# A change to a kernel

A Trainium2 kernel in Tile for eight cores. Each change is traced through the code before it is run; then its result is given, and at the end why.

## The inputs

From the reference program:

~~~python
kernel_name = 'mk_hybrid_d1_jaxref_r8_85569f'
~~~

The reference program's inputs, by name, type and shape, before any split over the cores:

~~~text
L0_attn_a_hidden_states: bfloat16 [2, 1024, 512]
L0_attn_a_Wq: bfloat16 [512, 512]
L0_attn_a_Wc: bfloat16 [512, 64]
L0_attn_a_Wk: bfloat16 [64, 512]
L0_attn_a_Wv: bfloat16 [64, 512]
L0_attn_a_Wo: bfloat16 [512, 512]
L0_attn_b_w_attn: bfloat16 [512, 1536]
L0_attn_b_b_attn: bfloat16 [1536]
L0_attn_b_w_proj: bfloat16 [512, 512]
L0_attn_b_b_proj: bfloat16 [512]
L0_ffn_lora_A: bfloat16 [8, 16, 512]
L0_ffn_lora_B: bfloat16 [8, 512, 16]
L0_ffn_W: bfloat16 [512, 512]
L0_ffn_bias: bfloat16 [512]
L0_ffn_lora_weights: bfloat16 [8]
~~~

## The kernel

This version passes the check below. Lines that stand in the diff are not repeated here, as marked.

~~~python
import math
import ml_dtypes
import numpy as np
import concourse.bass as bass
import concourse.tile as tile
from concourse import mybir
from concourse.libnrt import PhysicalAddress, get_dma_mask_from_physical, logical_to_physical_core_id
BF = mybir.dt.bfloat16
F32 = mybir.dt.float32
HF = mybir.dt.float16
ALU = mybir.AluOpType
ACTF = mybir.ActivationFunctionType
POOL = mybir.EngineType.Pool
NODE = 128
# ... lines 15 to 20 stand in the diff
    return logical_to_physical_core_id(lg, par, trn_type="TRN2")
def _engines(ps, dsts, per):
    taken, out = 0, []
    for pd in dsts:
        free = get_dma_mask_from_physical(ps, pd) & ~taken
        mine = [e for e in range(16) if free >> e & 1][:per]
        assert len(mine) == per, (ps, pd, hex(free))
        m = sum(1 << e for e in mine)
        taken |= m
        out.append(m)
    return out
def _bf(a):
    return np.asarray(a, np.float32).astype(ml_dtypes.bfloat16)
def _tables():
    pos = np.arange(1024, dtype=np.float32)
    inv = (1.0 / np.float32(10000.0) ** (np.arange(0, 16, 2, dtype=np.float32) / np.float32(16))).astype(np.float32)
    fr = inv[:, None] * pos[None, :]
    cos16 = np.cos(np.concatenate([fr, fr], 0)).astype(np.float32)
    sin16 = np.sin(np.concatenate([fr, fr], 0)).astype(np.float32)
    sin16[:8] *= -1.0
    cos = np.tile(cos16, (8, 1))
    sin = np.tile(sin16, (8, 1))
    base = np.float32(2 ** (-2 ** (-(math.log2(32) - 3))))
    slopes = (base ** np.arange(1, 33, dtype=np.float32)).astype(np.float32)
    s16 = slopes * np.float32(16)
# ... lines 46 to 74 stand in the diff
        self.i = {k.replace("L0_", ""): v for k, v in ins.items()}
    def sb(self, shape, dt, name):
        return self.pool.tile(shape, dt, name=name)
    def ms(self, shape, dt):
# ... lines 79 to 117 stand in the diff
        self.wo = sb([128, 4, 512], BF, "wo")
        self.wp = sb([128, 4, 512], BF, "wp")
        self.w = sb([128, 4, 512], BF, "w")
        self.la = sb([128, 512], BF, "la")
        self.lb = sb([128, 4, 8, 16], BF, "lb")
# ... lines 123 to 134 stand in the diff
            S.dma_start(out=self.lb[:, o], in_=I["ffn_lora_B"][:, 128 * o:128 * o + 128, :].rearrange("n p r -> p n r"))
# ... lines 136 to 154 stand in the diff
        ident = self.ident if dt == BF else self.ident_h[:]
        for k in range(4):
            nc.tensor.transpose(ps[:, k, :], xn[:, 128 * k:128 * k + 128], ident)
        if eng == "act":
            nc.scalar.copy(out=dst, in_=ps[:])
        else:
            nc.vector.tensor_copy(out=dst, in_=ps[:])
    def ln_pre(self, h):
        nc = self.nc
        st = self.wk_pool.tile([128, 4, 6], F32, name="st", tag="st")
        mv = self.wk_pool.tile([128, 4, 2], F32, name="mv", tag="mv")
        rs = self.wk_pool.tile([128, 4], F32, name="rs", tag="rs")
        for half in range(2):
            for j in (2 * half, 2 * half + 1):
# ... lines 169 to 212 stand in the diff
            self.nc.vector.tensor_scalar(out=self.kza[:, i, 512 * h:512 * h + 512], in0=self.kc_a[h][:], scalar1=self.hm[:, i:i + 1],
                                         scalar2=None, op0=ALU.mult)
    def v_a(self, h):
        nc = self.nc
        ps = self.ms([128, 4, 128], F32)
# ... lines 218 to 235 stand in the diff
        self.weff = self.sb([128, 4, 512], BF, "weff")
        lw32 = self.sb([128, 1], F32, "lw32")
        nc.vector.tensor_scalar(out=lw32[:], in0=self.lw[:], scalar1=2.0, scalar2=None, op0=ALU.mult)
        ps = self.ms([128, 512], BF)
# ... lines 240 to 282 stand in the diff
        sc = u["sc"] = self.sc()
        n = 128 * (u["t0"] + u["nt"] - u["qs"])
        u["n"], u["W"] = n, 128 * u["nt"]
        flat = sc[:].rearrange("p a b -> p (a b)")
        for i, h in enumerate(u["hs"]):
# ... lines 288 to 322 stand in the diff
        if u["last"]:
            self.norm(u)
    def norm(self, u):
        nc = self.nc
# ... lines 327 to 333 stand in the diff
        nc.vector.tensor_tensor(out=dst, in0=pv[:, :, 0:16].rearrange("p (j h) d -> p j h d", h=nh),
                                in1=rc.rearrange("p (j h o) -> p j h o", h=nh, o=1).broadcast_to([128, nt, nh, 16]), op=ALU.mult)
    def att_out(self, ph, c):
        nc = self.nc
        t0, nt = CHUNKS[c]
        ps = self.ms([128, 4, 128], BF)
        for j in range(nt):
            nc.tensor.transpose(ps[:, j, :], self.at[ph][:, t0 + j].rearrange("p h d -> p (h d)"), self.ident)
        nc.vector.tensor_copy(out=self.atT[ph][:, t0:t0 + nt, :], in_=ps[:, 0:nt, :])
        self.send_tiles(ph, c)
    def arms(self):
        for arm in self.tc.SwitchCoreId([POOL], n=4 * NODE):
            r = arm.logical % 8
            base = (arm.logical - r) % NODE
            par = arm.node_id_4 & 1
            yield arm, r, [_phys(base + j, par) for j in range(8)]
    def tr(self, src, dst, pd, m, sem):
        pa = PhysicalAddress.from_phys(pd)
        return bass.RemoteDMATransfer(dma_engine_mask=m, src=src, dst=bass.Dst(dst, rid=pa.rid, pnc=pa.pnc, write_sem=sem.sem))
    def send_tiles(self, ph, c):
        t0, nt = CHUNKS[c]
        sem, recv = self.sem[ph][c], self.a2[ph][c]
        for arm, r, ps in self.arms():
            own = [ps[r // 4 * 4 + (t0 + j) % 4] for j in range(nt)]
            ms = _engines(arm.pa.phys, own, 16 // nt)
            self.cc.remote_dma_fused([self.tr(self.atT[ph][:, t0 + j, :], recv[:, r % 4, :], own[j], ms[j], sem) for j in range(nt)])
            if r % 4 in [(t0 + j) % 4 for j in range(nt)]:
                self.cc.wait_inc(sem, 4 * (16 // nt), acquire=[recv[:]])
    def send_ln(self, c):
        t0, nt = CHUNKS[c]
        sem = self.sem["g"][c]
        for arm, r, ps in self.arms():
            if r % 4 in [(t0 + j) % 4 for j in range(nt)]:
                dst = [ps[r // 4 * 4 + j] for j in range(4)]
                ms = _engines(arm.pa.phys, dst, 4)
                t = 4 * (t0 // 4) + r % 4
                self.cc.remote_dma_fused([self.tr(self.l2o[c][:], self.l2[c][:, t - t0], dst[j], ms[j], sem) for j in range(4)])
        self.cc.wait_inc(sem, 4 * nt, acquire=[self.l2[c][:]])
    def send_out(self, c):
        t0, nt = CHUNKS[c]
        sem = self.sem["o"][c]
        recv = self.fin[c]
        for arm, r, ps in self.arms():
            if r % 4 in [(t0 + j) % 4 for j in range(nt)]:
                m = _engines(arm.pa.phys, [ps[0]], 8)
                j = r % 4 - t0 % 4
                self.cc.remote_dma_fused([self.tr(self.x4[c][:], recv[:, r // 4, j], ps[0], m[0], sem)])
            if r == 0:
                self.cc.wait_inc(sem, 2 * nt * 8, acquire=[recv[:]])
    def store(self, c):
        t0, nt = CHUNKS[c]
        for b in range(2):
            self.nc.sync.dma_start(out=self.out[b, 128 * t0:128 * (t0 + nt), :].rearrange("(t p) d -> p t d", p=128),
                                   in_=self.fin[c][:, b])
    def ln_tile(self, x, name):
        nc = self.nc
        st = self.wk_pool.tile([128, 6], F32, name="st1", tag="st1")
        mv = self.wk_pool.tile([128, 2], F32, name="mv1", tag="mv1")
        rs = self.wk_pool.tile([128, 1], F32, name="rs1", tag="rs1")
        nc.vector.bn_stats(out=st[:], in_=x[:])
        nc.vector.bn_aggr(out=mv[:], in_=st[:])
        nc.vector.tensor_scalar(out=mv[:, 1:2], in0=mv[:, 1:2], scalar1=EPS, scalar2=None, op0=ALU.add)
        nc.gpsimd.tensor_tensor(out=rs[:], in0=mv[:, 1:2], in1=self.mhalf[:], op=ALU.pow)
# ... lines 397 to 431 stand in the diff
        n = 128 * nt
# ... lines 433 to 477 stand in the diff
            tc.sbuf_pool(name="sb", bufs=1) as self.pool,
            tc.sbuf_pool(name="wkp", bufs=2) as self.wk_pool,
            tc.tile_pool(name="ps", bufs=1, space=bass.MemoryType.PSUM) as self.psum,
        ):
# ... lines 482 to 488 stand in the diff
            self.qa = sb([128, 1024], HF, "qa")
            self.kza = sb([128, 8, 1024], HF, "kza")
            self.va = sb([128, 8, 8, 17], BF, "va")
            self.vb = sb([128, 8, 8, 17], BF, "vb")
            self.qb = sb([128, 2, 1024], BF, "qb")
            self.kzb = sb([128, 8, 1024], BF, "kzb")
            self.kc_a = {}
            self.at = {p: sb([128, 8, 8, 16], BF, "at" + p) for p in "ab"}
            self.atT = {p: sb([128, 8, 128], BF, "atT" + p) for p in "ab"}
            self.a2 = {p: [sb([128, 4, 128], BF, f"a2{p}{c}") for c in range(3)] for p in "ab"}
            self.l2o = [sb([128, 4, 128], BF, f"l2o{c}") for c in range(3)]
            self.l2 = [sb([128, nt, 4, 128], BF, f"l2_{c}") for c, (_, nt) in enumerate(CHUNKS)]
            self.x2 = [sb([128, 512], F32, f"x2_{c}") for c in range(3)]
            self.x4 = [sb([128, 512], BF, f"x4_{c}") for c in range(3)]
# ... lines 503 to 518 stand in the diff
                self.sem = {"a": s[0:3], "b": s[3:6], "g": s[6:9], "o": s[9:12]}
# ... lines 520 to 597 stand in the diff
    Kern(tc, ins, outs).run()
~~~

## The check

Each version is built for the chip and then run in the instruction-level simulator with its race detector on. The run must end, and the outputs must be finite and agree with the reference within bounds. A version can fail by a data race, a semaphore race, a deadlock, NaN or inf, wrong values, a read of memory that it has not written, or a refusal by the build. The simulator fills memory that was never written with NaN and refuses most reads of bytes that still belong to an earlier tile. Tile gives a tile its slot at its first write; tiles of one tag take their slots in the order in which the code first writes them, while other ready work may be reordered; a deadlock over slots is found when the kernel is built.

## Change 1, to the kernel above

~~~diff
--- before.py
+++ after.py
@@ -15,6 +15,8 @@
 EPS = 1e-5
 CHUNKS = [(0, 4), (4, 2), (6, 2)]
 SHIFT_A = 60.0
+SHIFT_B = 50.0
+RATE = 1.1
 def input_shard_spec():
     return {}
 def _phys(lg, par):
@@ -46,29 +48,21 @@
     s1 = _bf(s16).astype(np.float32)
     s2 = _bf(s16 - s1).astype(np.float32)
     ph, pl = np.floor(pos / 32) * 32, pos % 32
-    augq = np.zeros((4, 128, 2, 1024), np.float32)
-    augk = np.zeros((4, 128, 2, 1024), np.float32)
+    qrow = np.stack([np.ones_like(pos)] * 3 + [ph, pl, ph, pl, np.zeros_like(pos)])
+    krow = np.zeros((4, 8, 8, 1024), np.float32)
     for g in range(4):
-        for grp in range(2):
-            for i in range(4):
-                h = 8 * g + 4 * grp + i
-                r = 32 * i + 16
-                for j, s in enumerate((s1[h], s2[h])):
-                    augq[g, r + 2 * j:r + 2 * j + 2, grp] = s
-                    augk[g, r + 2 * j, grp], augk[g, r + 2 * j + 1, grp] = ph, pl
-                    augq[g, r + 4 + 2 * j, grp], augq[g, r + 5 + 2 * j, grp] = ph, pl
-                    augk[g, r + 4 + 2 * j:r + 6 + 2 * j, grp] = -s
-    ident = np.eye(128, dtype=np.float32)
-    neg = np.where(np.arange(128)[:, None] > np.arange(128)[None, :], -1e30, 0.0)
-    row0 = np.zeros((128, 512), np.float32)
-    row0[0] = 1.0
-    cb = np.concatenate([ident, neg, row0], 1)
-    hm = np.zeros((128, 12), np.float32)
+        for i in range(8):
+            h = 8 * g + i
+            t = (s1[h].astype(np.float64) + s2[h].astype(np.float64)) * pos
+            for j in range(3):
+                krow[g, j, i] = _bf(t).astype(np.float32)
+                t = t - krow[g, j, i]
+            krow[g, 3:5, i] = -s1[h]
+            krow[g, 5:7, i] = -s2[h]
+    hm = np.zeros((128, 8), np.float32)
     for h in range(8):
         hm[16 * h:16 * h + 16, h] = 1.0
-    for i in range(4):
-        hm[32 * i:32 * i + 32, 8 + i] = 1.0
-    return cos, sin, _bf(augq), _bf(augk), _bf(cb), hm
+    return cos.astype(np.float16), sin.astype(np.float16), _bf(qrow), _bf(krow), _bf(np.eye(128)), hm
 class Kern:
     def __init__(self, tc, ins, outs):
         self.tc, self.nc, self.ins, self.out = tc, tc.nc, ins, outs[0]
@@ -79,39 +73,43 @@
         return self.psum.tile(shape, dt, name="ms", tag="ms", bufs=2)
     def load(self):
         nc, I = self.nc, self.i
-        cos, sin, augq, augk, cb, hm = _tables()
+        cos, sin, qrow, krow, ident, hm = _tables()
         t = {n: nc.inline_tensor(a, name="tb_" + n) for n, a in
-             dict(cos=cos, sin=sin, augq=augq, augk=augk, cb=cb, hm=hm).items()}
+             dict(cos=cos, sin=sin, qrow=qrow, krow=krow, ident=ident, hm=hm).items()}
         sb = self.sb
-        pid = nc.sync.partition_id()
-        g, b = pid % 4, pid // 4
-        xr = I["attn_a_hidden_states"][:, :, :].rearrange("b (t p) d -> p (b t) d", p=128)
+        S, A = nc.sync, nc.scalar
         self.xt = sb([128, 8, 512], BF, "xt")
-        self.cb = sb([128, 768], BF, "cb")
-        self.hm = sb([128, 12], F32, "hm")
+        self.id_t = sb([128, 128], BF, "ident")
+        self.hm = sb([128, 8], F32, "hm")
         self.wq = sb([128, 4, 128], BF, "wq")
         self.wqr = sb([128, 4, 8, 2, 8], BF, "wqr")
         self.wc = sb([128, 4, 128], BF, "wc")
         self.wk = sb([128, 128], BF, "wk")
         self.wkr = sb([128, 8, 2, 8], BF, "wkr")
         self.wv = sb([128, 128], BF, "wv")
-        self.cos = sb([128, 1024], F32, "cos")
-        self.sin = sb([128, 1024], F32, "sin")
-        nc.vector.memset(self.wc[:], 0.0)
-        nc.vector.memset(self.wk[:], 0.0)
-        nc.vector.memset(self.wv[:], 0.0)
-        S, A = nc.sync, nc.scalar
-        A.dma_start(out=self.cb[:], in_=t["cb"][:, :])
+        self.cos = sb([128, 1024], HF, "cos")
+        self.sin = sb([128, 1024], HF, "sin")
+        self.ident = self.id_t[:]
+        for w in (self.wc, self.wk, self.wv):
+            nc.vector.memset(w[:], 0.0)
+        for grp in range(2):
+            lo = 64 * (1 - grp)
+            nc.gpsimd.memset(self.qb[lo:lo + 64, grp, :], 0.0)
+            nc.gpsimd.memset(self.kzb[lo:lo + 64, 4 * grp:4 * grp + 4, :].rearrange("p a c -> p (a c)"), 0.0)
+        A.dma_start(out=self.id_t[:], in_=t["ident"][:, :])
         A.dma_start(out=self.wc[:, :, 0:64], in_=I["attn_a_Wc"][:, :].rearrange("(k p) c -> p k c", p=128))
-        A.dma_start(out=self.hm[:], in_=t["hm"][:, :])
         A.dma_start(out=self.cos[:], in_=t["cos"][:, :])
         A.dma_start(out=self.sin[:], in_=t["sin"][:, :])
+        A.dma_start(out=self.hm[:], in_=t["hm"][:, :])
+        pid = S.partition_id()
+        g, b = pid % 4, pid // 4
+        xr = I["attn_a_hidden_states"][:, :, :].rearrange("b (t p) d -> p (b t) d", p=128)
+        cols = bass.ds(g * 128, 128)
         for i in range(2):
             S.dma_start(out=self.xt[:, 2 * i:2 * i + 2, :], in_=xr[:, bass.ds(b * 8 + 2 * i, 2), :])
-        cols = bass.ds(g * 128, 128)
         S.dma_start(out=self.wk[0:64, :], in_=I["attn_a_Wk"][:, cols])
+        S.dma_start(out=self.wq[:], in_=I["attn_a_Wq"][:, cols].rearrange("(k p) c -> p k c", p=128))
         S.dma_start(out=self.wv[0:64, :], in_=I["attn_a_Wv"][:, cols])
-        S.dma_start(out=self.wq[:], in_=I["attn_a_Wq"][:, cols].rearrange("(k p) c -> p k c", p=128))
         for i in range(2, 4):
             S.dma_start(out=self.xt[:, 2 * i:2 * i + 2, :], in_=xr[:, bass.ds(b * 8 + 2 * i, 2), :])
         self.xo = sb([128, 2, 512], BF, "xo")
@@ -123,12 +121,8 @@
         self.lw = sb([128, 1], BF, "lw")
         self.br = sb([128, 2, 512], BF, "br")
         self.wat = sb([128, 4, 3, 128], BF, "wat")
-        self.bat = sb([1, 3, 128], BF, "bat")
-        self.augq = sb([128, 2, 1024], BF, "augq")
-        self.augk = sb([128, 2, 1024], BF, "augk")
-        nc.gpsimd.memset(self.br[:], 0.0)
-        for s in range(2):
-            S.dma_start(out=self.xo[:, s:s + 1, :], in_=xr[:, bass.ds(b * 8 + 4 * s + g, 1), :])
+        self.bqk = sb([128, 2], BF, "bqk")
+        self.bv = sb([128, 128], BF, "bv")
         S.dma_start(out=self.w[:], in_=I["ffn_W"][:, :].rearrange("(o p) d -> p o d", p=128))
         S.dma_start(out=self.la[:], in_=I["ffn_lora_A"][:, :, :].rearrange("n r d -> (n r) d"))
         for o in range(4):
@@ -136,19 +130,33 @@
         for n in range(8):
             S.dma_start(out=self.lw[16 * n:16 * n + 16, :],
                         in_=I["ffn_lora_weights"][n:n + 1].rearrange("(a b) -> a b", b=1).broadcast_to([16, 1]))
-        S.dma_start(out=self.br[0:1, 0, :], in_=I["ffn_bias"][:].rearrange("(a d) -> a d", a=1))
-        S.dma_start(out=self.br[0:1, 1, :], in_=I["attn_b_b_proj"][:].rearrange("(a d) -> a d", a=1))
+        for s in range(2):
+            S.dma_start(out=self.xo[:, s:s + 1, :], in_=xr[:, bass.ds(b * 8 + 4 * s + g, 1), :])
         S.dma_start(out=self.wo[:], in_=I["attn_a_Wo"][:, :].rearrange("(k p) c -> p k c", p=128))
+        S.dma_start(out=self.br[:, 0, :], in_=I["ffn_bias"][:].rearrange("(a d) -> a d", a=1).broadcast_to([128, 512]))
+        S.dma_start(out=self.br[:, 1, :], in_=I["attn_b_b_proj"][:].rearrange("(a d) -> a d", a=1).broadcast_to([128, 512]))
         war = I["attn_b_w_attn"][:, :].rearrange("(k p) (s c) -> p k s c", p=128, s=3)
-        for s in range(3):
+        for s in (1, 0, 2):
             S.dma_start(out=self.wat[:, :, s, :], in_=war[:, :, s, cols])
-        S.dma_start(out=self.bat[:], in_=I["attn_b_b_attn"][:].rearrange("(a s c) -> a s c", a=1, s=3)[:, :, cols])
-        S.dma_start(out=self.augq[:], in_=t["augq"][bass.ds(g, 1), :, :, :].rearrange("o p a c -> (o p) a c"))
-        S.dma_start(out=self.augk[:], in_=t["augk"][bass.ds(g, 1), :, :, :].rearrange("o p a c -> (o p) a c"))
+        ba = I["attn_b_b_attn"][:].rearrange("(s c o) -> s c o", s=3, o=1)
+        for s in range(2):
+            S.dma_start(out=self.bqk[:, s:s + 1], in_=ba[s, cols, :])
+        S.dma_start(out=self.bv[:], in_=I["attn_b_b_attn"][:].rearrange("(s a c) -> s a c", s=3, a=1)[2, :, cols].broadcast_to([128, 128]))
+        for grp in range(2):
+            lo = 64 * (1 - grp)
+            S.dma_start(out=self.qb[lo:lo + 8, grp, :], in_=t["qrow"][:, :])
+            S.dma_start(out=self.kzb[lo:lo + 8, 4 * grp:4 * grp + 4, :],
+                        in_=t["krow"][bass.ds(g, 1), :, 4 * grp:4 * grp + 4, :].rearrange("o p a c -> (o p) a c"))
         S.dma_start(out=self.wp[:], in_=I["attn_b_w_proj"][:, :].rearrange("(k p) c -> p k c", p=128))
-        self.ident = self.cb[:, 0:128]
-        self.neg = self.cb[:, 128:256]
-        self.row0 = self.cb[:, 256:768]
+    def clear(self):
+        G = self.nc.gpsimd
+        G.memset(self.va[:].rearrange("p a b c -> p (a b) c")[:, :, 16:17], 1.0)
+        G.memset(self.vb[:].rearrange("p a b c -> p (a b) c")[:, :, 16:17], 1.0)
+        for c in (1, 2):
+            G.memset(self.a2["a"][c][:], 0.0)
+            G.memset(self.a2["b"][c][:], 0.0)
+        for f in self.fin:
+            G.memset(f[:].rearrange("p a b c -> p (a b c)"), 0.0)
     def transpose_out(self, xn, dst, eng, dt=BF):
         nc = self.nc
         ps = self.ms([128, 4, 128], dt)
@@ -169,44 +177,64 @@
                 nc.vector.bn_stats(out=st[:, j, :], in_=self.xt[:, 4 * h + j, :])
                 nc.vector.bn_aggr(out=mv[:, j, :], in_=st[:, j, :])
             sl = slice(2 * half, 2 * half + 2)
-            nc.scalar.activation(out=rs[:, sl], in_=mv[:, sl, 1], func=ACTF.Ln, bias=self.eps[:])
-            nc.scalar.activation(out=rs[:, sl], in_=rs[:, sl], func=ACTF.Exp, scale=-0.5)
+            if h == 0:
+                nc.scalar.activation(out=rs[:, sl], in_=mv[:, sl, 1], func=ACTF.Ln, bias=self.eps[:])
+                nc.scalar.activation(out=rs[:, sl], in_=rs[:, sl], func=ACTF.Exp, scale=-0.5)
+            else:
+                nc.vector.tensor_scalar(out=rs[:, sl], in0=mv[:, sl, 1], scalar1=EPS, scalar2=None, op0=ALU.add)
+                nc.gpsimd.tensor_tensor(out=rs[:, sl], in0=rs[:, sl], in1=self.mhalf[:].broadcast_to([128, 2]), op=ALU.pow)
+        yield 2
         for j in range(4):
             xn = self.wk_pool.tile([128, 512], HF, name="xn", tag="xn")
             nc.vector.tensor_scalar(out=xn[:], in0=self.xt[:, 4 * h + j, :], scalar1=mv[:, j, 0:1], scalar2=rs[:, j:j + 1],
                                     op0=ALU.subtract, op1=ALU.mult)
             t = 4 * h + j
-            self.transpose_out(xn, self.lnT[:, :, 128 * t:128 * t + 128], "act", HF)
+            self.transpose_out(xn, self.lnT[:, :, 128 * t:128 * t + 128], "act" if h == 0 else "dve", HF)
+            yield 1
+    def evac(self, out, in_, h):
+        if h == 0:
+            self.nc.scalar.copy(out=out, in_=in_)
+        else:
+            self.nc.vector.tensor_copy(out=out, in_=in_)
     def lat(self, h):
         nc = self.nc
         ps = self.ms([128, 512], F32)
         for k in range(4):
             nc.tensor.matmul(ps[:], lhsT=self.wc[:, k, :], rhs=self.lnT[:, k, 512 * h:512 * h + 512], start=k == 0, stop=k == 3)
-        nc.scalar.copy(out=self.latT[:, 512 * h:512 * h + 512], in_=ps[:])
-    def rope(self, ps, dst, h):
+            if k < 3:
+                yield 0
+        self.evac(self.latT[:, 512 * h:512 * h + 512], ps[:], h)
+        yield 2
+    def rope(self, get, dst, h):
         nc = self.nc
         sl = slice(512 * h, 512 * h + 512)
-        t1 = self.wk_pool.tile([128, 512], F32, name="t1", tag="t1")
-        t2 = self.wk_pool.tile([128, 512], F32, name="t2", tag="t2")
-        nc.vector.tensor_tensor(out=t1[:], in0=ps[:, 0, :], in1=self.cos[:, sl], op=ALU.mult)
-        nc.vector.tensor_tensor(out=t2[:], in0=ps[:, 1, :], in1=self.sin[:, sl], op=ALU.mult)
-        nc.vector.tensor_tensor(out=dst, in0=t1[:], in1=t2[:], op=ALU.add)
+        t = []
+        for v, tab in enumerate((self.cos, self.sin)):
+            ps = self.ms([128, 512], F32)
+            for _ in get(v, ps):
+                yield 0
+            x = self.wk_pool.tile([128, 512], F32, name=f"t{v}", tag=f"t{v}")
+            nc.vector.tensor_tensor(out=x[:], in0=ps[:], in1=tab[:, sl], op=ALU.mult)
+            t.append(x)
+            yield 1
+        nc.vector.tensor_tensor(out=dst, in0=t[0][:], in1=t[1][:], op=ALU.add)
     def q_a(self, h):
         nc = self.nc
-        ps = self.sc()
-        for v, w in enumerate((self.wq, self.wqr)):
+        def get(v, ps):
             for k in range(4):
-                nc.tensor.matmul(ps[:, v, :], lhsT=(w[:, k, :] if v == 0 else w[:, k].rearrange("p a b c -> p (a b c)")),
-                                 rhs=self.lnT[:, k, 512 * h:512 * h + 512], start=k == 0, stop=k == 3)
-        self.rope(ps, self.qa[:, 512 * h:512 * h + 512], h)
+                w = self.wq[:, k, :] if v == 0 else self.wqr[:, k].rearrange("p a b c -> p (a b c)")
+                nc.tensor.matmul(ps[:], lhsT=w, rhs=self.lnT[:, k, 512 * h:512 * h + 512], start=k == 0, stop=k == 3)
+                if k < 3:
+                    yield
+        yield from self.rope(get, self.qa[:, 512 * h:512 * h + 512], h)
     def k_a(self, h):
         nc = self.nc
-        ps = self.sc()
-        nc.tensor.matmul(ps[:, 0, :], lhsT=self.wk[:], rhs=self.latT[:, 512 * h:512 * h + 512], start=True, stop=True)
-        nc.tensor.matmul(ps[:, 1, :], lhsT=self.wkr[:].rearrange("p a b c -> p (a b c)"),
-                         rhs=self.latT[:, 512 * h:512 * h + 512], start=True, stop=True)
+        def get(v, ps):
+            w = self.wk[:] if v == 0 else self.wkr[:].rearrange("p a b c -> p (a b c)")
+            nc.tensor.matmul(ps[:], lhsT=w, rhs=self.latT[:, 512 * h:512 * h + 512], start=True, stop=True)
+            return ()
         kc = self.wk_pool.tile([128, 512], HF, name="kc", tag="kc", bufs=2)
-        self.rope(ps, kc[:], h)
+        yield from self.rope(get, kc[:], h)
         self.kc_a[h] = kc
     def kz_a(self, h, hs):
         for i in hs:
@@ -218,18 +246,18 @@
         for j in range(4):
             t = 4 * h + j
             nc.tensor.matmul(ps[:, j, :], lhsT=self.latT[:, 128 * t:128 * t + 128], rhs=self.wv[:], start=True, stop=True)
-        nc.vector.tensor_copy(out=self.va[:, 4 * h:4 * h + 4, :, 0:16], in_=ps[:].rearrange("p t (h d) -> p t h d", h=8))
+        self.evac(self.va[:, 4 * h:4 * h + 4, :, 0:16], ps[:].rearrange("p t (h d) -> p t h d", h=8), h)
+        yield 1
     def prep_early(self):
         nc = self.nc
         self.ident_h = self.sb([128, 128], HF, "identh")
-        nc.vector.tensor_copy(out=self.ident_h[:], in_=self.ident)
+        nc.scalar.copy(out=self.ident_h[:], in_=self.ident)
         for half in range(2):
-            nc.vector.tensor_copy(out=self.wkr[:, :, half, :],
+            nc.gpsimd.tensor_copy(out=self.wkr[:, :, half, :],
                                   in_=self.wk[:].rearrange("p (h s d) -> p h s d", h=8, s=2)[:, :, 1 - half, :])
         for half in range(2):
-            for k in range(4):
-                nc.vector.tensor_copy(out=self.wqr[:, k, :, half, :],
-                                      in_=self.wq[:, k, :].rearrange("p (h s d) -> p h s d", h=8, s=2)[:, :, 1 - half, :])
+            nc.gpsimd.tensor_copy(out=self.wqr[:, :, :, half, :],
+                                  in_=self.wq[:].rearrange("p k (h s d) -> p k h s d", h=8, s=2)[:, :, :, 1 - half, :])
     def prep_lora(self):
         nc = self.nc
         self.lbT = self.sb([128, 512], BF, "lbT")
@@ -240,43 +268,36 @@
         for o in range(4):
             nc.tensor.transpose(ps[:, 128 * o:128 * o + 128], self.lb[:, o].rearrange("p n r -> p (n r)"), self.ident)
         nc.vector.tensor_scalar(out=self.lbT[:], in0=ps[:], scalar1=lw32[:], scalar2=None, op0=ALU.mult)
-    def prep_weff(self, d):
-        nc = self.nc
-        ps = self.ms([128, 512], F32)
-        nc.tensor.matmul(ps[:], lhsT=self.la[:, 128 * d:128 * d + 128], rhs=self.lbT[:], start=True, stop=False, skip_group_check=True)
-        for o in range(4):
-            nc.tensor.matmul(ps[:, 128 * o:128 * o + 128], lhsT=self.w[:, o, 128 * d:128 * d + 128], rhs=self.ident,
-                             start=False, stop=o == 3, skip_group_check=True)
-        nc.vector.tensor_copy(out=self.weff[:, d, :], in_=ps[:])
-    def prep_b(self):
-        nc = self.nc
-        self.wqk = self.sb([128, 4, 2, 2, 4, 32], BF, "wqk")
-        self.bqk = self.sb([128, 2, 2, 4, 32], BF, "bqk")
-        self.bv = self.sb([128, 128], BF, "bv")
-        nc.gpsimd.memset(self.wqk[:].rearrange("p a b c d e -> p (a b c d e)"), 0.0)
-        nc.gpsimd.memset(self.bqk[:].rearrange("p b c d e -> p (b c d e)"), 0.0)
-        nc.gpsimd.memset(self.bv[:], 0.0)
-    def prep_b2(self):
-        nc = self.nc
-        for s in range(2):
-            for k in range(4):
-                nc.gpsimd.tensor_copy(out=self.wqk[:, k, s, :, :, 0:16].rearrange("p g h d -> p (g h) d"),
-                                      in_=self.wat[:, k, s, :].rearrange("p (h d) -> p h d", h=8))
-            nc.gpsimd.tensor_copy(out=self.bqk[0:1, s, :, :, 0:16].rearrange("p g h d -> p (g h) d"),
-                                  in_=self.bat[:, s, :].rearrange("p (h d) -> p h d", h=8))
-        nc.gpsimd.tensor_copy(out=self.bv[0:1, :], in_=self.bat[:, 2, :])
+        self.bqk32 = self.sb([128, 2], F32, "bqk32")
+        nc.vector.tensor_copy(out=self.bqk32[:], in_=self.bqk[:])
+        yield 1
+        for d in range(4):
+            ps = self.ms([128, 512], F32)
+            nc.tensor.matmul(ps[:], lhsT=self.la[:, 128 * d:128 * d + 128], rhs=self.lbT[:], start=True, stop=False, skip_group_check=True)
+            yield 0
+            for o in range(4):
+                nc.tensor.matmul(ps[:, 128 * o:128 * o + 128], lhsT=self.w[:, o, 128 * d:128 * d + 128], rhs=self.ident,
+                                 start=False, stop=o == 3, skip_group_check=True)
+            nc.vector.tensor_copy(out=self.weff[:, d, :], in_=ps[:])
+            yield 1
     def sc(self):
         return self.psum.tile([128, 2, 512], F32, name="sc", tag="sc", bufs=2)
     def units(self, ph):
         us = []
         for c, (t0, nt) in enumerate(CHUNKS):
             nh = 8 // nt
-            for hg in range(8 // nh):
-                kts = range(8 if ph == "a" else t0 + nt)
-                for kt in kts:
-                    qs = t0 if ph == "a" else max(t0, kt)
-                    us.append(dict(ph=ph, c=c, t0=t0, nt=nt, nh=nh, hg=hg, hs=range(hg * nh, hg * nh + nh), kt=kt, qs=qs,
-                                   first=kt == 0, last=kt == kts[-1]))
+            nhg = 8 // nh
+            last = 7 if ph == "a" else t0 + nt - 1
+            order = [(hg, kt) for hg in range(nhg) for kt in range(last + 1)]
+            if ph == "a" and c == 0:
+                order = [(hg, kt) for half in range(2) for hg in range(nhg) for kt in range(4 * half, 4 * half + 4)]
+            for hg, kt in order:
+                qs = t0 if ph == "a" else max(t0, kt)
+                pair = ph == "a" and c == 0
+                us.append(dict(ph=ph, c=c, t0=t0, nt=nt, nh=nh, hg=hg, hs=range(hg * nh, hg * nh + nh), kt=kt, qs=qs,
+                               bank=(ph, c, hg // 2 if pair else hg), off=136 * (hg % 2) if pair else 0,
+                               first=kt == 0 and not (pair and hg % 2), last=kt == last,
+                               end=kt == last and hg == nhg - 1, begin=kt == 0 and hg == 0))
         return us
     def S(self, u):
         nc = self.nc
@@ -288,35 +309,34 @@
             o = flat[:, i * u["W"]:i * u["W"] + n]
             kt = slice(128 * u["kt"], 128 * u["kt"] + 128)
             q = slice(128 * u["qs"], 128 * u["qs"] + n)
-            if u["ph"] == "a":
-                nc.tensor.matmul(o, lhsT=self.kza[:, h, kt], rhs=self.qa[:, q], start=True, stop=True, skip_group_check=True)
-            else:
-                diag = u["kt"] >= u["t0"]
-                nc.tensor.matmul(o, lhsT=self.kzb[:, h, kt], rhs=self.qb[:, h // 4, q], start=True, stop=not diag, skip_group_check=True)
-                if diag:
-                    nc.tensor.matmul(o[:, 0:128], lhsT=self.ident, rhs=self.neg, start=False, stop=True, skip_group_check=True)
+            kz, qq = (self.kza, self.qa[:, q]) if u["ph"] == "a" else (self.kzb, self.qb[:, h // 4, q])
+            nc.tensor.matmul(o, lhsT=kz[:, h, kt], rhs=qq, start=True, stop=True, skip_group_check=True)
     def E(self, u):
         nc = self.nc
         n, W, nh = u["n"], u["W"], u["nh"]
-        p = u["p"] = self.wk_pool.tile([128, 1024], BF, name="pt", tag="pt", bufs=3)
+        p = u["p"] = self.wk_pool.tile([128, 1024], BF, name="pt", tag="pt", bufs=4)
         src = u["sc"][:].rearrange("p a b -> p (a b)").rearrange("p (h w) -> p h w", w=W)[:, :, 0:n]
         dst = p[:].rearrange("p (h w) -> p h w", w=W)[:, :, 0:n]
         if u["ph"] == "a":
-            nc.scalar.activation(out=dst, in_=src, func=ACTF.Exp, scale=0.25, bias=self.nshift[:])
+            nc.scalar.activation(out=dst, in_=src, func=ACTF.Exp, scale=0.25, bias=-SHIFT_A)
         else:
-            nc.scalar.activation(out=dst, in_=src, func=ACTF.Exp, scale=1.0 / 16.0)
+            nc.scalar.activation(out=dst, in_=src, func=ACTF.Exp, scale=1.0 / 16.0, bias=-SHIFT_B)
+            if u["kt"] >= u["t0"]:
+                d = dst[:, :, 0:128]
+                nc.gpsimd.affine_select(out=d, in_=d, pattern=[[0, nh], [1, 128]], compare_op=ALU.is_ge, fill=self.zero,
+                                        base=0, channel_multiplier=-1)
     def PV(self, u):
         nc = self.nc
-        key = (u["ph"], u["c"], u["hg"])
-        if u["first"]:
-            self.pv = self.psum.tile([128, 512], F32, name="pv", tag="pv", bufs=2)
+        first = u["first"]
+        if first:
+            self.pvs[u["bank"]] = self.psum.tile([128, 512], F32, name="pv", tag="pv", bufs=2)
+        pv = self.pvs[u["bank"]]
         v = self.va if u["ph"] == "a" else self.vb
         d = u["qs"] - u["t0"]
-        first = u["first"]
         for i, h in enumerate(u["hs"]):
             for j in range(d, u["nt"]):
-                idx = j * u["nh"] + i
-                nc.tensor.matmul(self.pv[:, 17 * idx:17 * idx + 17],
+                idx = u["off"] + 17 * (j * u["nh"] + i)
+                nc.tensor.matmul(pv[:, idx:idx + 17],
                                  lhsT=u["p"][:, i * u["W"] + 128 * (j - d):i * u["W"] + 128 * (j - d) + 128],
                                  rhs=v[:, u["kt"], h, :], start=first, stop=u["last"], skip_group_check=True)
                 first = False
@@ -327,7 +347,7 @@
         nt, nh = u["nt"], u["nh"]
         c0 = (64 if u["ph"] == "b" else 0) + 8 * u["t0"] + u["hg"] * 8
         rc = self.rc[:, c0:c0 + 8]
-        pv = self.pv[:, 0:136].rearrange("p (x e) -> p x e", e=17)
+        pv = self.pvs[u["bank"]][:, u["off"]:u["off"] + 136].rearrange("p (x e) -> p x e", e=17)
         nc.vector.reciprocal(out=rc, in_=pv[:, :, 16])
         at = self.at[u["ph"]]
         dst = at[:, u["t0"]:u["t0"] + nt, u["hg"] * nh:u["hg"] * nh + nh, :]
@@ -397,35 +417,43 @@
         xn = self.wk_pool.tile([128, 512], BF, name="xn1", tag="xn1")
         nc.vector.tensor_scalar(out=xn[:], in0=x[:], scalar1=mv[:, 0:1], scalar2=rs[:], op0=ALU.subtract, op1=ALU.mult)
         return xn
-    def lin(self, lhs, w, bias):
+    def lin(self, lhs, w):
         nc = self.nc
         ps = self.ms([128, 512], F32)
-        if bias is not None:
-            nc.tensor.matmul(ps[:], lhsT=self.row0[:, 0:128], rhs=bias, start=True, stop=False)
         for k in range(4):
-            nc.tensor.matmul(ps[:], lhsT=lhs(k), rhs=w[:, k, :], start=(k == 0 and bias is None), stop=k == 3)
+            nc.tensor.matmul(ps[:], lhsT=lhs(k), rhs=w[:, k, :], start=k == 0, stop=k == 3)
+            if k < 3:
+                yield 0
         return ps
+    def padd(self, x, which, name):
+        y = self.wk_pool.tile([128, 512], F32, name=name, tag=name, bufs=2)
+        self.nc.gpsimd.tensor_tensor(out=y[:], in0=x[:], in1=self.br[:, which, :], op=ALU.add)
+        return y
+    def ffn(self, xn, res, dst):
+        nc = self.nc
+        lT = self.wk_pool.tile([128, 4, 128], BF, name="lT", tag="lT")
+        self.transpose_out(xn, lT[:], "dve")
+        yield 1
+        ps = yield from self.lin(lambda k: lT[:, k, :], self.weff)
+        nc.vector.tensor_tensor(out=dst[:], in0=ps[:], in1=res[:], op=ALU.add)
     def mid(self, c):
         nc = self.nc
         slot = 0 if c == 0 else 1
-        ps = self.lin(lambda k: self.a2["a"][c][:, k, :], self.wo, None)
+        ps = yield from self.lin(lambda k: self.a2["a"][c][:, k, :], self.wo)
         x1 = self.wk_pool.tile([128, 512], F32, name="x1", tag="x1", bufs=2)
         nc.vector.tensor_tensor(out=x1[:], in0=ps[:], in1=self.xo[:, slot, :], op=ALU.add)
-        yield
         xn = self.ln_tile(x1, "m1")
-        yield
-        lT = self.wk_pool.tile([128, 4, 128], BF, name="lT", tag="lT")
-        self.transpose_out(xn, lT[:], "dve")
-        yield
-        ps = self.lin(lambda k: lT[:, k, :], self.weff, self.br[:, 0, :])
-        x2 = self.x2[c]
-        nc.vector.tensor_tensor(out=x2[:], in0=ps[:], in1=x1[:], op=ALU.add)
-        yield
+        x1b = self.padd(x1, 0, "x1b")
+        yield 3
+        x2 = self.wk_pool.tile([128, 512], F32, name="x2", tag="x2", bufs=2)
+        yield from self.ffn(xn, x1b, x2)
         xn = self.ln_tile(x2, "m2")
-        yield
+        self.nc.gpsimd.tensor_tensor(out=self.x2[c][:], in0=x2[:], in1=self.br[:, 1, :], op=ALU.add)
+        yield 3
         self.transpose_out(xn, self.l2o[c][:], "dve")
         self.send_ln(c)
-        yield
+        yield 4
+        yield from self.qkv(c)
     def qkv(self, c):
         nc = self.nc
         t0, nt = CHUNKS[c]
@@ -433,45 +461,44 @@
         sl = slice(128 * t0, 128 * t0 + n)
         l2 = self.l2[c]
         for s in (1, 0):
-            for grp in range(2):
-                ps = self.ms([128, 512], F32)
-                nc.tensor.matmul(ps[:, 0:n], lhsT=self.bqk[:, s, grp].rearrange("p h d -> p (h d)"), rhs=self.row0[:, 0:n],
-                                 start=True, stop=False)
-                for k in range(4):
-                    nc.tensor.matmul(ps[:, 0:n], lhsT=self.wqk[:, k, s, grp].rearrange("p h d -> p (h d)"), rhs=l2[:, :, k, :],
-                                     start=False, stop=k == 3)
-                if s == 0:
-                    nc.vector.tensor_tensor(out=self.qb[:, grp, sl], in0=ps[:, 0:n], in1=self.augq[:, grp, sl], op=ALU.add)
-                else:
-                    kc = self.wk_pool.tile([128, 512], BF, name="kcb", tag="kcb", bufs=2)
-                    nc.vector.tensor_tensor(out=kc[:, 0:n], in0=ps[:, 0:n], in1=self.augk[:, grp, sl], op=ALU.add)
-                    for i in range(4):
-                        nc.vector.tensor_scalar(out=self.kzb[:, 4 * grp + i, sl], in0=kc[:, 0:n], scalar1=self.hm[:, 8 + i:9 + i],
-                                                scalar2=None, op0=ALU.mult)
-                yield
+            ps = self.ms([128, 512], F32)
+            for k in range(4):
+                nc.tensor.matmul(ps[:, 0:n], lhsT=self.wat[:, k, s, :], rhs=l2[:, :, k, :], start=k == 0, stop=k == 3)
+                if k < 3 and (nt == 4 or k == 1):
+                    yield 0
+            if s == 0:
+                for grp in range(2):
+                    r = slice(64 * grp, 64 * grp + 64)
+                    nc.vector.tensor_scalar(out=self.qb[r, grp, sl], in0=ps[r, 0:n], scalar1=self.bqk32[r, 0:1], scalar2=None, op0=ALU.add)
+            else:
+                kc = self.wk_pool.tile([128, 512], BF, name="kcb", tag="kcb", bufs=2)
+                nc.vector.tensor_scalar(out=kc[:, 0:n], in0=ps[:, 0:n], scalar1=self.bqk32[:, 1:2], scalar2=None, op0=ALU.add)
+                for i in range(8):
+                    r = slice(64 * (i // 4), 64 * (i // 4) + 64)
+                    nc.vector.tensor_scalar(out=self.kzb[r, i, sl], in0=kc[r, 0:n], scalar1=self.hm[r, i:i + 1],
+                                            scalar2=None, op0=ALU.mult)
+            yield 1
         ps = self.ms([128, 4, 128], F32)
         for j in range(nt):
-            nc.tensor.matmul(ps[:, j, :], lhsT=self.row0[:, 0:128], rhs=self.bv[:], start=True, stop=False)
             for k in range(4):
-                nc.tensor.matmul(ps[:, j, :], lhsT=l2[:, j, k, :], rhs=self.wat[:, k, 2, :], start=False, stop=k == 3)
-        nc.vector.tensor_copy(out=self.vb[:, t0:t0 + nt, :, 0:16], in_=ps[:, 0:nt].rearrange("p t (h d) -> p t h d", h=8))
-        yield
+                nc.tensor.matmul(ps[:, j, :], lhsT=l2[:, j, k, :], rhs=self.wat[:, k, 2, :], start=k == 0, stop=k == 3)
+            if j < nt - 1:
+                yield 0
+        nc.vector.tensor_tensor(out=self.vb[:, t0:t0 + nt, :, 0:16], in0=ps[:, 0:nt].rearrange("p t (h d) -> p t h d", h=8),
+                                in1=self.bv[:].rearrange("p (o h d) -> p o h d", o=1, h=8).broadcast_to([128, nt, 8, 16]), op=ALU.add)
+        yield 1
     def tail(self, c):
         nc = self.nc
-        ps = self.lin(lambda k: self.a2["b"][c][:, k, :], self.wp, self.br[:, 1, :])
+        ps = yield from self.lin(lambda k: self.a2["b"][c][:, k, :], self.wp)
         x3 = self.wk_pool.tile([128, 512], F32, name="x3", tag="x3", bufs=2)
         nc.vector.tensor_tensor(out=x3[:], in0=ps[:], in1=self.x2[c][:], op=ALU.add)
-        yield
         xn = self.ln_tile(x3, "m3")
-        yield
-        lT = self.wk_pool.tile([128, 4, 128], BF, name="lT", tag="lT")
-        self.transpose_out(xn, lT[:], "dve")
-        yield
-        ps = self.lin(lambda k: lT[:, k, :], self.weff, self.br[:, 0, :])
-        nc.vector.tensor_tensor(out=self.x4[c][:], in0=ps[:], in1=x3[:], op=ALU.add)
+        x3b = self.padd(x3, 0, "x3b")
+        yield 3
+        yield from self.ffn(xn, x3b, self.x4[c])
         self.send_out(c)
         self.store(c)
-        yield
+        yield 1
     def run(self):
         tc, nc = self.tc, self.nc
         with (
@@ -482,7 +509,7 @@
             sb = self.sb
             self.eps = sb([128, 1], F32, "eps")
             self.mhalf = sb([128, 1], F32, "mhalf")
-            self.nshift = sb([128, 1], F32, "nshift")
+            self.pvs = {}
             self.rc = sb([128, 128], F32, "rc")
             self.lnT = sb([128, 4, 1024], HF, "lnT")
             self.latT = sb([128, 1024], HF, "latT")
@@ -503,16 +530,11 @@
             self.fin = [sb([128, 2, nt, 512], BF, f"fin{c}") for c, (_, nt) in enumerate(CHUNKS)]
             nc.vector.memset(self.eps[:], EPS)
             nc.vector.memset(self.mhalf[:], -0.5)
-            nc.vector.memset(self.nshift[:], -SHIFT_A)
+            nc.scalar.preload_act_table_set("natural_log_exp_and_others")
             self.load()
-            nc.gpsimd.memset(self.va[:].rearrange("p a b c -> p (a b) c")[:, :, 16:17], 1.0)
-            nc.gpsimd.memset(self.vb[:].rearrange("p a b c -> p (a b) c")[:, :, 16:17], 1.0)
-            for c in (1, 2):
-                nc.gpsimd.memset(self.a2["a"][c][:], 0.0)
-                nc.gpsimd.memset(self.a2["b"][c][:], 0.0)
-            for f in self.fin:
-                nc.gpsimd.memset(f[:].rearrange("p a b c -> p (a b c)"), 0.0)
-            self.prep_b()
+            self.prep_early()
+            self.clear()
+            self.zero = nc.gpsimd.to_reg(0.0)
             shared = [t[:] for p in "ab" for t in self.a2[p]] + [t[:] for t in self.l2] + [t[:] for t in self.fin]
             with tc.collective(replica_groups=[list(range(8))], shared_outs=shared, sems=12) as self.cc:
                 s = self.cc.sems
@@ -520,78 +542,79 @@
                 with tc.manual_schedule(engines={mybir.EngineType.PE, mybir.EngineType.Activation, mybir.EngineType.DVE}):
                     self.body()
     def body(self):
-        self.prep_early()
-        self.ln_pre(0)
-        self.lat(0)
-        self.k_a(0)
-        self.q_a(0)
+        for gen in (self.ln_pre(0), self.lat(0), self.k_a(0), self.q_a(0)):
+            for _ in gen:
+                pass
         self.kz_a(0, range(2))
-        self.v_a(0)
-        self.ln_pre(1)
-        self.lat(1)
-        self.k_a(1)
-        self.kz_a(1, range(2))
-        self.v_a(1)
-        def rest():
-            for i in range(2, 8):
-                self.kz_a(0, [i])
-                self.kz_a(1, [i])
-                yield
-            self.q_a(1)
-            yield
-            self.prep_lora()
-            yield
-            for d in range(4):
-                self.prep_weff(d)
-                yield
-            self.prep_b2()
-            yield
-        ua, ub = self.units("a"), self.units("b")
-        us = ua + ub
-        fill = {0: [(rest(), 1)]}
-        na = [0]
+        for _ in self.v_a(0):
+            pass
+        def half1():
+            self.kz_a(0, (2, 3))
+            yield from self.ln_pre(1)
+            self.kz_a(0, range(4, 8))
+            yield from self.lat(1)
+            yield from self.k_a(1)
+            self.kz_a(1, range(2))
+            yield from self.v_a(1)
+            for i in range(2, 8, 2):
+                self.kz_a(1, [i, i + 1])
+                yield 1
+            yield from self.q_a(1)
+            yield from self.prep_lora()
+        us = self.units("a") + self.units("b")
+        N = len(us)
+        end = {(u["ph"], u["c"]): k for k, u in enumerate(us) if u["end"]}
+        starts = {0: [half1()]}
+        mids = [self.mid(c) for c in range(3)]
         for c in range(3):
-            na.append(na[-1] + sum(1 for u in ua if u["c"] == c))
-        nb = [len(ua)]
-        for c in range(3):
-            nb.append(nb[-1] + sum(1 for u in ub if u["c"] == c))
-        for c in range(3):
-            fill.setdefault(na[c + 1] + 3, []).append((self.mid(c), 2 if c < 2 else 1))
-        qstart = {0: na[2] + 7, 1: na[3] + 7, 2: nb[1] + 5}
-        for c in range(3):
-            fill.setdefault(qstart[c], []).append((self.qkv(c), 1))
+            starts.setdefault(end["a", c] + 4, []).append(mids[c])
         for c in range(2):
-            fill.setdefault(nb[c + 1] + 4, []).append((self.tail(c), 2))
+            starts.setdefault(end["b", c] + 5, []).append(self.tail(c))
         active = []
-        N = len(us)
+        hold = None
+        credit = 0.0
+        def step(item, k):
+            nonlocal hold
+            r = next(item[0], None)
+            hold = item if r == 0 else None
+            if r is None:
+                active.remove(item)
+            elif r > 1:
+                item[1] = k + r
+            return r is not None
+        def finish(item, k):
+            while item in active and step(item, k):
+                pass
         self.S(us[0])
         self.S(us[1])
         for k, u in enumerate(us):
             self.E(u)
             if k + 2 < N:
                 nxt = us[k + 2]
-                if nxt["ph"] == "b" and nxt["first"] and nxt["hg"] == 0:
-                    for gen, _ in [a for a in active if a[0].__name__ == "qkv"]:
-                        for _ in gen:
-                            pass
-                    for key in sorted(x for x in fill if x > k):
-                        for it in list(fill[key]):
-                            if it[0].__name__ == "qkv" and qstart[nxt["c"]] == key:
-                                fill[key].remove(it)
-                                for _ in it[0]:
-                                    pass
+                if nxt["ph"] == "b" and nxt["begin"]:
+                    if hold is not None and hold[0] is not mids[nxt["c"]]:
+                        it = hold
+                        while hold is not None:
+                            step(it, k)
+                    for it in [a for a in active if a[0] is mids[nxt["c"]]]:
+                        finish(it, k)
                 self.S(nxt)
-            self.PV(u)
-            if u["last"] and u["hg"] == 8 // u["nh"] - 1:
-                self.att_out(u["ph"], u["c"])
-            active += [[g_, e] for g_, e in fill.pop(k, [])]
-            for a in list(active):
-                if k % a[1] == 0:
-                    if next(a[0], "done") == "done":
-                        active.remove(a)
-        for a in active:
-            for _ in a[0]:
-                pass
+            if k >= 1:
+                self.PV(us[k - 1])
+                if us[k - 1]["end"]:
+                    self.att_out(us[k - 1]["ph"], us[k - 1]["c"])
+            active += [[g_, k] for g_ in starts.pop(k, [])]
+            credit = min(credit + RATE * u["n"] * u["nh"] / 1024, 2.0)
+            while credit >= 1.0:
+                item = hold or next((a for a in active if a[1] <= k), None)
+                if item is None:
+                    break
+                step(item, k)
+                credit -= 1.0
+        self.PV(us[-1])
+        self.att_out("b", 2)
+        for it in list(active):
+            finish(it, N)
         for _ in self.tail(2):
             pass
 def kernel(tc, ins, outs):
~~~

### Trace

1. Hunks in order.
- Constants: `SHIFT_B`, `RATE`.
- `_tables`: `qrow` (8×1024) and `krow` (4,8,8,1024) replace augq/augk; cos and sin become fp16; the mask leaves.
- `load`: memsets of `qb` and `kzb` halves, alibi rows by DMA, broadcast biases; `clear` gathers the Pool memsets.
- `ln_pre`, `lat`, `rope`, `q_a`, `k_a`, `v_a`: generators, tag `ms` instead of `sc`.
- `prep_early`: copies on Pool and ScalarE; `prep_lora` absorbs weff.
- `units`: new order and paired `pv` banks. `E`: immediate bias, `affine_select`, `pt` bufs 4. `PV`, `norm`: `off`.
- `lin`, `padd`, `ffn`, `mid`, `qkv`, `tail`: biases added outside PE.
- `run`, `body`: table preload, `zero`, credit scheduler, PV one unit late.

2. Names before use. `load` touches `self.qb` and `self.kzb`. Both are made by `sb(...)` ahead of `self.load()`, as are `va`, `vb`, `a2` and `fin` for `clear`. `self.ident` is set inside `load`, before `prep_early`. `nshift`, `row0` and `neg` have no printed reader left. `bqk32` is written in `prep_lora`, whose completion is checked in step 7.

3. Do alibi rows collide with head rows? grp 0 gives `lo`=64: rows 64-127 zeroed, 64-71 loaded, while `qkv` writes `r`=0:64. grp 1 gives `lo`=0 and rows 64-127 from `qkv`. Heads 4·grp..4·grp+3 occupy partitions 64·grp..64·grp+63, so all 128 rows of each operand have a writer. The product is (t0+t1+t2)·1 − s1·(ph+pl) − s2·(ph+pl) = s·(k−q), the old value. Row 7 is zero on both sides. Three bf16 parts carry about 24 bits. Values agree.

4. Does the late mask overflow? The mask is now applied after Exp. The largest slope is 2^-0.25 ≈ 0.84. In a diagonal block k−q is at most 127, so the exponent is near 107−50 = 57 plus content: about 6e24, finite in bf16. Without the shift 107 would overflow. Beyond the first 128 columns of a diagonal unit every q exceeds k. The predicate is −p+j ≥ 0, keeping query ≥ key, the complement of the old `neg`. The diagonal weight near e^-50 ≈ 2e-22 is a normal fp32 number, and its reciprocal is finite. `affine_select` works on SBUF `pt`, legal for Pool; PV reads that same tile, a tracked dependency. ScalarE takes bias as an immediate by the Trainium skill's page "ScalarE: Activation LUTs", which also lists exp and ln in one set. Whether the builder accepts these calls has no visible contradiction.

5. Paired banks. Phase a, c=0: nt=4, nh=2, four hg. Order is hg 0..3 with kt 0..3, then hg 0..3 with kt 4..7. hg 0,1 share one `pv` tile at offsets 0 and 136; hg 2,3 share the other. Only hg 0 and hg 2 at kt 0 have `first`. Could hg 1 add to stale data? By the PSUM page, `first_mm` clears the whole bank's bits, and only hg 0's columns 0-135 are set afterwards, so hg 1's first write at 136-271 overwrites. Later starts are False, so no clear hits a partial sum. Two tiles are live with bufs=2; c=1 asks for the first slot only after hg 1's `norm`. While `norm` of hg 0 reads the bank, PE writing hg 1 is the same tile and bank, and the bank tracking serializes it. Banks: ms 2 + sc 4 + pv 2 = 8. Exact fit.

6. Does `half1` deliver operands before S reads them? Each early unit adds 1.1 (512·2/1024).
- k=0: kz heads 2,3 and statistics, yield 2. S(us[4]) comes at k=2: met.
- k=2: credit capped at 2, two tiles; k=3, k=4: the others; k=5: kz heads 4-7 and the first `lat` matmul. S(us[8]) comes at k=6, after k=5's steps: met by one trip.
- k=6, 7, 8: rest of `lat`, then ready at 10. k=10: both rope halves; k=11: the sum, `kz_a(1, range(2))` and `v_a(1)`. S(us[16]) comes at k=14: met.
- k=12, 13, 14: heads 2-7 of half 1, before k=18.
- k=15..22: nine steps finish `q_a(1)`; S(us[32]) comes at k=30: met.

7. `prep_lora` has eight more steps, ending about k=30. `mid(0)` starts at 31+4=35 and reads `weff` later, so that is closed. Phase b begins at unit 64; at k=62 the loop finishes `mids[0]` before `S`. Units 80 and 92 do likewise at k=78 and 90, with mids started at 51 and 67. The last trip leaves PV of unit 107 and `att_out("b", 2)` outside the loop.

8. Could an open `ms` tile deadlock two slots? Every `yield 0` follows a matmul into a live tile, and `hold` forces the next step onto that same generator. `att_out` may take the other slot and releases it through a DVE copy already next in order. Before `finish(mids[...])` a foreign hold is drained. After the loop `finish` goes through `active` without draining: could two remain? `tail(0)` joins at 84 and needs about nine steps plus one wait of 3; units 90-98 mostly add 1.1 each, so it ends near k=101. `tail(1)` from 96 is then alone. A lone hold is simply finished. Not met.

9. Work tags. `xn1`, `lT`, `x1b`, `x2` and `x3b` have two slots. mid(0) is done by 62 and mid(2) starts at 67; mid(1) is forced by 78 and tail(0) starts at 84; mid(2) ends by 90. At most two generators overlap.

10. Pool order. `affine_select` and the pow operations share Pool with `wait_inc`. All cores share one order, each wait follows its own sends, and a send depends only on work placed ahead. No cycle found.

11. Bias algebra. `x1b`=x1+ffn_bias feeds x2; `self.x2[c]`=x2+b_proj feeds x3; x3b feeds x4. The v bias enters in the `vb` add, and q/k biases as [P,1] scalars on matching partitions. LayerNorm still sees x2 and x3 with the right terms. For `wqr`, both sides are [128,4,8,8] and both halves are written.

12. Space: the large table drops (augq/augk 8 KiB, cos/sin 4 KiB, wqk 4 KiB) roughly cover `padd` tiles, x2, bv and one `pt`. There is no growth.

13. Forecast: no fault is found on any schedule. The riskiest new access is S(us[8]) reading `kza` heads 4-5, one trip after the k=5 step writes them; `self.kz_a(0, range(4, 8))` at that step closes it. What risk remains is the builder's acceptance of the immediate bias and register fill.

Verdict before the run: it passes the check (chance of passing: 77 in 100).

### Result

The version passed the check.

## Why change 1 passed

A near version produced NaN or inf:

~~~text
concourse.bass_interp.WorkerFailure: Worker process crashed during simulation: 5 (exit code 1)
Worker 5 raised bass_rust.NonfiniteError: dt.float32@sc_3773_set:[[1024, 128], [1, 1024]]_acted has 231 nonfinite elements, 0.176239013671875%
~~~

From that version to this one:

~~~diff
--- before.py
+++ after.py
@@ -16,4 +16,5 @@
 CHUNKS = [(0, 4), (4, 2), (6, 2)]
 SHIFT_A = 60.0
+SHIFT_B = 50.0
 RATE = 1.1
 def input_shard_spec():
@@ -320,5 +321,5 @@
             nc.scalar.activation(out=dst, in_=src, func=ACTF.Exp, scale=0.25, bias=-SHIFT_A)
         else:
-            nc.scalar.activation(out=dst, in_=src, func=ACTF.Exp, scale=1.0 / 16.0)
+            nc.scalar.activation(out=dst, in_=src, func=ACTF.Exp, scale=1.0 / 16.0, bias=-SHIFT_B)
             if u["kt"] >= u["t0"]:
                 d = dst[:, :, 0:128]
~~~

The easiest place to break was the move of the causal mask from before the exponential to after it. `E` now runs Exp on unmasked scores and only then does `affine_select` zero the future keys. In a diagonal block the position term reaches slope·(k−q) = 0.8409·127 ≈ 106.8 for the first head. fp32 exp overflows above about 88.7. `bias=-SHIFT_B` brings the peak to about 56.8 plus content, which is finite. A constant shift cancels between the numerator and the ones-column sum. A diagonal weight near e^-50 ≈ 2e-22 is still a normal number.

The near version differs only in lacking this bias. Its message names an activated fp32 `sc` tile with 231 nonfinite elements out of 128·1024 (0.176 %). With zero content, differences of 106 or more give 253 elements in the first head, and 126 or more give 3 in the second. That is 256, close to 231. The unit is likely a diagonal one holding those two heads; the message does not name it, and how worker 5 maps to `pid % 4` is not printed.

The deciding rule is fp32 range applied to the code; the message shows that the simulator rejects a nonfinite activation result, before any later select could replace it.

On a chip. No chip run of this version is shown, and a pass in the simulator leaves that open.

The trace in hindsight. Step 4 decided it: "Without the shift 107 would overflow" is exactly the near version's failure. Step 10 is false where it says the operations "share Pool with `wait_inc`". By default `wait_inc` executes nothing and holds no engine; later accesses to the `acquire=` buffers wait. Step 8's "ends near k=101" is false. Counting the credit trip by trip, `tail(0)` steps once each at k=84, 85, 86 and 87, twice at 90, once each at 92, 93 and 94, and is exhausted at k=95. That count is what makes `tail(1)` alone from 96; an end at 101 would have left both active, against the step's own conclusion, which holds. Step 13 ranks the `kza` read as riskiest, although step 4 already held the tighter case. The recounted schedule in step 6 holds: k=5 writes heads 4-7, k=6 reads them, and q_a(1) ends at k=22. The result settles the doubt about builder acceptance of the immediate bias and the register fill.

To carry over. When a mask moves from before an exponential to after it, compute the largest unmasked exponent, position bias included, and check that the shift keeps it below fp32 overflow while the smallest needed row sum stays a normal number.
